# A change to a kernel

A Trainium2 kernel in Tile. Each change is traced through the code before it is run; then its result is given, and at the end why.

## The kernel

This version passes the check below. Parts that the changes do not touch are left out, as marked.

~~~python
import math
from contextlib import ExitStack
import numpy as np
import concourse.bass as bass
import concourse.tile as tile
from concourse import mybir
from concourse._compat import with_exitstack
F32 = mybir.dt.float32
AF = mybir.ActivationFunctionType
ALU = mybir.AluOpType
AX = mybir.AxisListType
PSUM = bass.MemoryType.PSUM
DRAM = bass.MemoryType.DRAM
P = 128
E = 256
H, D, K = 16, 16, 4
HG = 4
NG = H // HG
NF = D // 2
NX, FF = 8, 256
# ... lines 21 to 24 left out
NEG = -3.0e38
ROUND = 8388608.0
TWO_PI_HI = 6.28125
TWO_PI_LO = 2.0 * math.pi - TWO_PI_HI
PI_DOWN = 3.1415925
C_ID, C_TRI, C_BLK, C_CAUSAL, C_ROPE, C_END = 0, 128, 256, 384, 512, 512 + 3 * NF
# ... lines 31 to 55 left out
):
    nc = tc.nc
    N = x.shape[0]
    S = N // B
    NT = N // P
    TB = S // P
    NI = S // 512
    TPR = NT // 16
    CAP = math.ceil(N / NX)
    cpool = ctx.enter_context(tc.tile_pool(name="const", bufs=1))
    dpool = ctx.enter_context(tc.tile_pool(name="dram", bufs=1, space=DRAM))
    cst = cpool.tile([P, C_END], F32, name="cst")
    nc.sync.dma_start(out=cst, in_=consts)
    ident = cst[:, C_ID:C_TRI]
    tri = cst[:, C_TRI:C_BLK]
    blk = cst[:, C_BLK:C_CAUSAL]
    causal = cst[:, C_CAUSAL:C_ROPE]
    inv_f = cst[:, C_ROPE : C_ROPE + NF]
    cos_1 = cst[:, C_ROPE + NF : C_ROPE + 2 * NF]
    sin_1 = cst[:, C_ROPE + 2 * NF : C_END]
    ones = cpool.tile([P, P], F32, name="ones")
    nc.vector.memset(ones, 1.0)
    eps = cpool.tile([P, 1], F32, name="eps")
    nc.vector.memset(eps, EPS)
    half_pi = cpool.tile([P, 1], F32, name="half_pi")
    nc.vector.memset(half_pi, math.pi / 2)
    x_1 = [dpool.tile([S, E], F32, name=f"x_1_{b}") for b in range(B)]
    x_2 = [dpool.tile([S, E], F32, name=f"x_2_{b}") for b in range(B)]
    def rows(ap, t, n):
        return ap[t * P : (t + n) * P, :].rearrange("(t p) d -> p t d", p=P)
    def bcast(ap, shape):
        return ap.to_broadcast(shape)
    def norm_transposed(pool, psum, src, n, dst):
        stats = pool.tile([P, n, 6], F32, name="stats", tag="stats")
        mv = pool.tile([P, n, 2], F32, name="mv", tag="mv")
        for i in range(n):
            nc.vector.bn_stats(out=stats[:, i, :], in_=src[:, i, :])
            nc.vector.bn_aggr(out=mv[:, i, :], in_=stats[:, i, :])
        rstd = pool.tile([P, n], F32, name="rstd", tag="rstd")
        nc.scalar.activation(rstd, mv[:, :, 1], AF.Sqrt, bias=eps)
        nc.vector.reciprocal(rstd, rstd)
        for i in range(0, n, 2):
            xn = pool.tile([P, 2, E], F32, name="xn", tag="xn", bufs=2)
            ps = psum.tile([P, 2, 2 * P], F32, name="ps_t", tag="misc")
            for j in range(2):
                nc.vector.tensor_scalar(
                    xn[:, j, :], src[:, i + j, :], mv[:, i + j, 0:1], rstd[:, i + j : i + j + 1],
                    ALU.subtract, ALU.mult,
                )
                for c in range(2):
                    nc.tensor.transpose(
                        ps[:, c, j * P : (j + 1) * P], xn[:, j, c * P : (c + 1) * P], ident
                    )
            nc.scalar.copy(dst[:, :, i * P : (i + 2) * P], ps)
            yield
    def exclusive_scan(pool, src, n, w, tag):
# ... lines 112 to 115 left out
        while s < n:
            nxt = pool.tile([P, n, w], F32, name="scan", tag=tag, bufs=2)
# ... lines 118 to 122 left out
    def route(pool, psum, logits, score):
# ... lines 124 to 129 left out
        nc.vector.tensor_reduce(col, prob, AX.X, ALU.add)
        nc.vector.reciprocal(col, col)
        nc.vector.tensor_tensor(prob, prob, bcast(col.unsqueeze(2), full), ALU.mult)
        rank = pool.tile(full, F32, name="rank")
        before = pool.tile(full, F32, name="before")
        CH = min(16, NT)
        for c in range(0, NT, CH):
            pc = prob[:, c : c + CH, :]
            ahead = pool.tile([P, CH, NX, NX], F32, name="ahead", tag="ahead")
            for e in range(NX):
                nc.vector.tensor_tensor(
                    ahead[:, :, 0 : e + 1, e], bcast(pc[:, :, e : e + 1], [P, CH, e + 1]),
                    pc[:, :, 0 : e + 1], ALU.is_gt,
                )
                if e + 1 < NX:
                    nc.vector.tensor_tensor(
                        ahead[:, :, e + 1 : NX, e], bcast(pc[:, :, e : e + 1], [P, CH, NX - e - 1]),
                        pc[:, :, e + 1 : NX], ALU.is_ge,
                    )
            nc.vector.tensor_reduce(rank[:, c : c + CH, :], ahead, AX.X, ALU.add)
            nc.gpsimd.tensor_tensor(
                ahead, ahead, bcast(pc.unsqueeze(2), [P, CH, NX, NX]), ALU.mult
            )
            nc.vector.tensor_reduce(before[:, c : c + CH, :], ahead, AX.X, ALU.add)
        sel = pool.tile(full, F32, name="sel")
        nc.vector.tensor_scalar(sel, before, THRESHOLD, None, ALU.is_lt)
        nc.vector.tensor_scalar(rank, rank, 1.0, None, ALU.add)
        nc.vector.tensor_tensor(rank, prob, rank, ALU.subtract)
        nc.vector.tensor_tensor(rank, rank, sel, ALU.mult)
        nc.vector.tensor_scalar(sel, sel, 1.0, 1e9, ALU.subtract, ALU.mult)
        by_row = pool.tile([P, TPR, 16, NX], F32, name="by_row")
        nc.vector.tensor_tensor(
            by_row.rearrange("p g r e -> p r g e"), rank.rearrange("p (r g) e -> p r g e", g=TPR),
            sel.rearrange("p (r g) e -> p r g e", g=TPR), ALU.add,
        )
        ranked = pool.tile([P, TPR * P], F32, name="ranked")
        ps = psum.tile([P, 512], F32, name="ps_r", tag="misc")
        for g in range(TPR):
            nc.tensor.transpose(
                ps[:, g * P : (g + 1) * P], by_row[:, g].rearrange("p r e -> p (r e)"), ident
            )
        nc.vector.tensor_copy(ranked, ps[:, 0 : TPR * P])
        least = pool.tile([P, 1], F32, name="least", tag="least", bufs=2)
        nc.vector.memset(least, -8.0)
        mask = pool.tile([P, TPR * P], F32, name="mask")
        for i in range(28):
            step = 8.0 * 2.0**-i
            tried = pool.tile([P, 1], F32, name="tried", tag="tried", bufs=2)
            nc.vector.tensor_scalar(tried, least, step, None, ALU.add)
            count = pool.tile([P, 1], F32, name="count", tag="count", bufs=2)
            nc.vector.tensor_scalar(mask, ranked, tried, None, ALU.is_ge, ALU.add, accum_out=count)
            ps = psum.tile([P, 512], F32, name="ps_c", tag="misc")
            nc.tensor.matmul(ps[:, 0:1], lhsT=blk, rhs=count, start=True, stop=True)
            rise = pool.tile([P, 1], F32, name="rise", tag="rise", bufs=2)
            nc.vector.tensor_scalar(rise, ps[:, 0:1], CAP - 0.5, step, ALU.is_ge, ALU.mult)
            nxt = pool.tile([P, 1], F32, name="least", tag="least", bufs=2)
            nc.vector.tensor_tensor(nxt, least, rise, ALU.add)
            least = nxt
        above = pool.tile(full, F32, name="above")
        equal = pool.tile(full, F32, name="equal")
        count = pool.tile([P, 1], F32, name="count", tag="count", bufs=2)
        for op, dst in ((ALU.is_gt, above), (ALU.is_ge, equal)):
            if op == ALU.is_gt:
                nc.vector.tensor_scalar(mask, ranked, least, None, op, ALU.add, accum_out=count)
            else:
                nc.vector.tensor_scalar(mask, ranked, least, None, op)
            ps = psum.tile([P, TPR, P], F32, name="ps_m", tag="misc")
            for g in range(TPR):
                nc.tensor.transpose(ps[:, g, :], mask[:, g * P : (g + 1) * P], ident)
            nc.vector.tensor_copy(
                dst.rearrange("p (r g) e -> p g r e", g=TPR),
                ps.rearrange("p g (r e) -> p g r e", e=NX),
            )
        nc.vector.tensor_tensor(equal, equal, above, ALU.subtract)
        ps = psum.tile([P, 512], F32, name="ps_c", tag="misc")
        nc.tensor.matmul(ps[:, 0:1], lhsT=blk, rhs=count, start=True, stop=True)
        room = pool.tile([P, 1], F32, name="room")
        nc.vector.tensor_scalar(room, ps[:, 0:1], -1.0, float(CAP), ALU.mult, ALU.add)
        room_e = pool.tile([P, NX], F32, name="room_e")
        nc.vector.tensor_scalar(room_e, ident[:, 0:NX], room, None, ALU.mult)
        ps = psum.tile([P, 512], F32, name="ps_c", tag="misc")
        nc.tensor.matmul(ps[:, 0:NX], lhsT=ones, rhs=room_e, start=True, stop=True)
        nc.vector.tensor_copy(room_e, ps[:, 0:NX])
        ps = psum.tile([P, NT, NX], F32, name="ps_s", tag="misc")
        nc.tensor.matmul(ps, lhsT=ones, rhs=equal, start=True, stop=True)
        earlier = exclusive_scan(pool, ps, NT, NX, "scan_e")
        ps = psum.tile([P, NT, NX], F32, name="ps_s", tag="misc")
        nc.tensor.matmul(ps, lhsT=tri, rhs=equal, start=True, stop=True)
        nc.vector.tensor_tensor(earlier, ps, earlier, ALU.add)
        nc.vector.tensor_tensor(earlier, earlier, bcast(room_e.unsqueeze(1), full), ALU.is_lt)
        nc.vector.tensor_tensor(equal, equal, earlier, ALU.mult)
        nc.vector.tensor_tensor(above, above, equal, ALU.add)
        nc.vector.scalar_tensor_tensor(score, prob, 0.5, above, ALU.mult, ALU.mult)
    def experts(source, sink):
        with tc.tile_pool(name="ffn", bufs=1) as pool, tc.tile_pool(
            name="ffn_misc", bufs=2, space=PSUM
        ) as psum:
            w1 = pool.tile([P, 2, NX * FF], F32, name="w1")
            w2 = pool.tile([P, 2, NX, E], F32, name="w2")
            wg = pool.tile([P, 2, NX], F32, name="wg")
            xs = pool.tile([P, NT, E], F32, name="xs")
            xnT = pool.tile([P, 2, N], F32, name="xnT")
            score = pool.tile([P, NT, NX], F32, name="score")
            nc.scalar.dma_start(out=wg, in_=w_gate.rearrange("(c p) e -> p c e", p=P))
            for t in range(0, NT, 4):
                nc.sync.dma_start(out=xs[:, t : t + 4, :], in_=source(t, 4))
            nc.scalar.dma_start(out=w1, in_=w_1.rearrange("(c p) f -> p c f", p=P))
            nc.scalar.dma_start(out=w2, in_=w_2.rearrange("(c p) e d -> p c e d", p=P))
            with tc.tile_pool(name="route", bufs=1) as rpool, tc.tile_pool(
                name="route_ps", bufs=1, space=PSUM
            ) as rpsum:
                logits = rpsum.tile([P, NT, NX], F32, name="logits")
                for t in range(0, NT, 4):
                    for _ in norm_transposed(
                        rpool, psum, xs[:, t : t + 4, :], 4, xnT[:, :, t * P : (t + 4) * P]
                    ):
                        pass
                    for i in range(t, t + 4):
                        for c in range(2):
                            nc.tensor.matmul(
                                logits[:, i, :], lhsT=xnT[:, c, i * P : (i + 1) * P],
                                rhs=wg[:, c, :], start=c == 0, stop=c == 1,
                            )
                route(rpool, psum, logits, score)
            with tc.tile_pool(name="hid", bufs=3) as hpool, tc.tile_pool(
                name="hid_ps", bufs=3, space=PSUM
            ) as hpsum:
                def hidden(t, e):
                    hT = hpool.tile([P, 2, 512], F32, name="hT")
                    for f in range(2):
                        ph = hpsum.tile([P, 512], F32, name="ph")
                        at = e * FF + f * P
                        for c in range(2):
                            nc.tensor.matmul(
                                ph, lhsT=w1[:, c, at : at + P],
                                rhs=xnT[:, c, t * P : t * P + 512], start=c == 0, stop=c == 1,
                            )
                        nc.scalar.activation(hT[:, f, :], ph, AF.Gelu)
                    return hT
                def output(t, e, hT):
                    for i in range(0, 4, 2):
                        po = hpsum.tile([P, 2, E], F32, name="po")
                        for j in range(2):
                            at = (i + j) * P
                            for f in range(2):
                                nc.tensor.matmul(
                                    po[:, j, :], lhsT=hT[:, f, at : at + P], rhs=w2[:, f, e, :],
                                    start=f == 0, stop=f == 1,
                                )
                        for j in range(2):
                            at = t + i + j
                            nc.vector.scalar_tensor_tensor(
                                xs[:, at, :], po[:, j, :], score[:, at, e : e + 1], xs[:, at, :],
                                ALU.mult, ALU.add,
                            )
                    if e == NX - 1:
                        nc.sync.dma_start(out=sink(t, 4), in_=xs[:, t : t + 4, :])
                units = [(t, e) for t in range(0, NT, 4) for e in range(NX)]
                last = None
                for t, e in units:
                    hT = hidden(t, e)
                    if last is not None:
                        output(*last)
                    last = (t, e, hT)
# ... lines 294 to 342 stand in the diff
                            ps[:, j, 0:GW], lhsT=xnT[:, c, (t + j) * P : (t + j + 1) * P],
                            rhs=wa[:, c, g, :], start=c == 0, stop=c == 1,
                        )
                nc.scalar.copy(
                    qk[:, :, t : t + 2, :].rearrange("p s t w -> p t s w"),
# ... lines 348 to 355 stand in the diff
                )
                yield
            n3 = node.rearrange("p t h k -> p (t h) k")
            s3 = [P, TB * HG, K]
            one = pool.tile([P, TB * HG], F32, name="one", tag="one")
# ... lines 361 to 376 stand in the diff
            nc.vector.tensor_scalar(base, pos, ROUND, None, ALU.add)
            nc.vector.tensor_scalar(base, base, ROUND, None, ALU.subtract)
            nc.vector.tensor_tensor(over, base, pos, ALU.is_gt)
            nc.vector.tensor_tensor(base, base, over, ALU.subtract)
# ... lines 381 to 604 stand in the diff
    experts(lambda t, n: rows(x_2[t // TB], t % TB, n), lambda t, n: rows(out, t, n))
def build(nc, B, S, arrays):
    args = [
        nc.dram_tensor(n, a.shape, mybir.dt.from_np(a.dtype), kind="ExternalInput").ap()
        for n, a in arrays.items()
    ]
    args.append(nc.dram_tensor("out", (B * S, E), F32, kind="ExternalOutput").ap())
    with tile.TileContext(nc) as tc:
        macaron_kernel(tc, *args, B)
def layouts(L0_attn_x, L0_attn_Wq, L0_attn_Wk, L0_attn_Wv, L0_attn_Wr, L0_attn_Wo,
            L0_ffn_gate_w, L0_ffn_w1, L0_ffn_w2):
    a = np.ascontiguousarray
    x = np.asarray(L0_attn_x)
    groups = [
        np.asarray(w).reshape(E, NG, -1) for w in (L0_attn_Wq, L0_attn_Wk, L0_attn_Wv, L0_attn_Wr)
    ]
    return {
        "x": a(x.reshape(-1, E)),
        "w_att": a(np.concatenate(groups, axis=2)),
        "w_o": a(L0_attn_Wo),
        "w_gate": a(np.asarray(L0_ffn_gate_w).T),
        "w_1": a(np.asarray(L0_ffn_w1).transpose(2, 0, 1).reshape(E, NX * FF)),
        "w_2": a(np.asarray(L0_ffn_w2).transpose(2, 0, 1)),
        "consts": constants(),
    }
def kernel(**inputs):
    import concourse.bacc as bacc
    from concourse.bass_utils import run_bass_kernel_spmd
    B, S, _ = inputs["L0_attn_x"].shape
    arrays = layouts(**inputs)
    nc = bacc.Bacc("TRN2", target_bir_lowering=False, num_devices=1)
    build(nc, B, S, arrays)
    r = run_bass_kernel_spmd(nc, [arrays], core_ids=[0])
    return r.results[0]["out"].reshape(B, S, E)
~~~

## The check

Each version is built for the chip and then run in the instruction-level simulator with its race detector on. The run must end, and the outputs must be finite and agree with the reference within bounds. A version can fail by a data race, a semaphore race, a deadlock, NaN or inf, wrong values, a read of memory that it has not written, or a refusal by the build. The simulator fills memory that was never written with NaN and refuses most reads of bytes that still belong to an earlier tile. Tile gives a tile its slot at its first write; tiles of one tag take their slots in the order in which the code first writes them, while other ready work may be reordered; a deadlock over slots is found when the kernel is built.

## Change 1, to the kernel above

~~~diff
--- before.py
+++ after.py
@@ -294,49 +294,85 @@
                 output(*last)
     def attention():
         pool = actx.enter_context(tc.tile_pool(name="att", bufs=1))
-        ps_sc = actx.enter_context(tc.tile_pool(name="ps_sc", bufs=3, space=PSUM))
-        ps_po = actx.enter_context(tc.tile_pool(name="ps_po", bufs=1, space=PSUM))
-        ps_mi = actx.enter_context(tc.tile_pool(name="ps_mi", bufs=1, space=PSUM))
+        ps_rg = actx.enter_context(tc.tile_pool(name="ps_rg", bufs=5, space=PSUM))
+        ps_ac = actx.enter_context(tc.tile_pool(name="ps_ac", bufs=1, space=PSUM))
         wa = pool.tile([P, 2, NG, GW], F32, name="wa")
         wo = pool.tile([P, 2, E], F32, name="wo")
         nc.scalar.dma_start(out=wa, in_=w_att.rearrange("(c p) g w -> p c g w", p=P))
         nc.scalar.dma_start(out=wo, in_=w_o.rearrange("(c p) d -> p c d", p=P))
         slot_q = pool.tile([P, 4, HG, 32], F32, name="slot_q")
         slot_k = pool.tile([P, 4, HG, 32], F32, name="slot_k")
-        slot_n = pool.tile([P, 4, HG, 32], F32, name="slot_n")
         slot_m = pool.tile([P, 4, HG, 32], F32, name="slot_m")
-        for s in (slot_q, slot_k, slot_n, slot_m):
+        for s in (slot_q, slot_k, slot_m):
             nc.gpsimd.memset(s, 0.0)
         nc.gpsimd.memset(slot_k[:, :, :, 0:1], 1.0)
-        acc = ps_po.tile([P, 512], F32, name="acc")
-        nc.vector.memset(acc, 0.0)
+        acc = [ps_ac.tile([P, 512], F32, name=f"acc_{p}") for p in range(2)]
+        den = ps_ac.tile([P, 512], F32, name="den")
+        nc.vector.memset(den, 0.0)
         seqs = {}
-        def transposed(slot, tag, bufs, copy):
-            ps = ps_mi.tile([P, 512], F32, name="ps_t", tag="misc")
-            for i in range(4):
-                nc.tensor.transpose(
-                    ps[:, i * P : (i + 1) * P], slot[:, i].rearrange("p h w -> p (h w)"), ident
-                )
-            dst = pool.tile([P, 512], F32, name=tag, tag=tag, bufs=bufs)
-            copy(dst, ps)
-            return dst
+        outs = {}
+        def bank(name):
+            return ps_rg.tile([P, 512], F32, name=name, tag="ring")
+        def layer_norm(b):
+            xnT = pool.tile([P, 2, S], F32, name="xnT", tag="xnT")
+            seqs[b] = xnT
+            stats = pool.tile([P, TB, 6], F32, name="stats", tag="stats")
+            mv = pool.tile([P, TB, 2], F32, name="mv", tag="mv")
+            rstd = pool.tile([P, TB], F32, name="rstd", tag="rstd")
+            def read(t):
+                xs = pool.tile([P, 4, E], F32, name="xs", tag="xs", bufs=2)
+                nc.sync.dma_start(out=xs, in_=rows(x_1[b], t, 4))
+                return xs
+            nxt = read(0)
+            yield
+            yield
+            for t in range(TB):
+                if t % 4 == 0:
+                    xs, nxt = nxt, read((t + 4) % TB)
+                nc.vector.bn_stats(out=stats[:, t, :], in_=xs[:, t % 4, :])
+                nc.vector.bn_aggr(out=mv[:, t, :], in_=stats[:, t, :])
+                if t % 2:
+                    yield
+            nc.scalar.activation(rstd, mv[:, :, 1], AF.Sqrt, bias=eps)
+            nc.vector.reciprocal(rstd, rstd)
+            yield
+            made = []
+            def turn():
+                t, xn = made.pop(0)
+                ps = bank("ps_t").rearrange("p (c n) -> p c n", c=2)
+                for j in range(2):
+                    for c in range(2):
+                        nc.tensor.transpose(
+                            ps[:, c, j * P : (j + 1) * P], xn[:, j, c * P : (c + 1) * P], ident
+                        )
+                nc.scalar.copy(xnT[:, :, t * P : (t + 2) * P], ps)
+            for t in range(0, TB, 2):
+                if t % 4 == 0:
+                    xs, nxt = nxt, read(t + 4) if t + 4 < TB else None
+                xn = pool.tile([P, 2, E], F32, name="xn", tag="xn", bufs=2)
+                for j in range(2):
+                    nc.vector.tensor_scalar(
+                        xn[:, j, :], xs[:, t % 4 + j, :], mv[:, t + j, 0:1],
+                        rstd[:, t + j : t + j + 1], ALU.subtract, ALU.mult,
+                    )
+                made.append((t, xn))
+                yield
+                if len(made) > 1:
+                    turn()
+            yield
+            turn()
+            yield
         def prepare(b, g, u):
             if g == 0:
-                xs = pool.tile([P, TB, E], F32, name="xs", tag="xs", bufs=2)
-                xnT = pool.tile([P, 2, S], F32, name="xnT", tag="xnT")
-                seqs[b] = xs, xnT
-                for t in range(0, TB, 4):
-                    nc.sync.dma_start(out=xs[:, t : t + 4, :], in_=rows(x_1[b], t, 4))
-                yield
-                yield from norm_transposed(pool, ps_mi, xs, TB, xnT)
-            xs, xnT = seqs[b]
-            qk = pool.tile([P, 2, TB, HG * D], F32, name="qk", tag="qk")
-            v = pool.tile([P, TB, HG, D + 1], F32, name="v", tag="v", bufs=2)
-            node = pool.tile([P, TB, HG, K], F32, name="node", tag="node")
-            nc.gpsimd.memset(v[:, :, :, D : D + 1], 1.0)
+                yield from layer_norm(b)
+            xnT = seqs[b]
             w = HG * D
+            qk = pool.tile([P, 2, TB, w], F32, name="qk", tag="qk")
+            v = pool.tile([P, TB, HG, D], F32, name="v", tag="v")
+            node = pool.tile([P, TB, HG, K], F32, name="node", tag="node", bufs=2)
+            share = pool.tile([P, TB, HG, K], F32, name="share", tag="share", bufs=2)
             for t in range(0, TB, 2):
-                ps = ps_mi.tile([P, 2, 256], F32, name="ps_a", tag="misc")
+                ps = bank("ps_a").rearrange("p (t w) -> p t w", t=2)
                 for j in range(2):
                     for c in range(2):
                         nc.tensor.matmul(
@@ -348,8 +384,7 @@
                     ps[:, :, 0 : 2 * w].rearrange("p t (s w) -> p t s w", s=2),
                 )
                 nc.scalar.copy(
-                    v[:, t : t + 2, :, 0:D],
-                    ps[:, :, 2 * w : 3 * w].rearrange("p t (h d) -> p t h d", h=HG),
+                    v[:, t : t + 2].rearrange("p t h d -> p t (h d)"), ps[:, :, 2 * w : 3 * w]
                 )
                 nc.scalar.copy(
                     node[:, t : t + 2].rearrange("p t h k -> p t (h k)"), ps[:, :, 3 * w : GW]
@@ -361,16 +396,19 @@
             nc.vector.tensor_reduce(one, n3, AX.X, ALU.max)
             nc.vector.tensor_tensor(n3, n3, bcast(one.unsqueeze(2), s3), ALU.subtract)
             nc.scalar.activation(n3, n3, AF.Exp)
+            yield
             nc.vector.tensor_reduce(one, n3, AX.X, ALU.add)
             nc.vector.reciprocal(one, one)
             nc.vector.tensor_tensor(n3, n3, bcast(one.unsqueeze(2), s3), ALU.mult)
             yield
+            nc.gpsimd.tensor_scalar(share, node, 1e-8, 1.0, ALU.add, ALU.mult)
             flat = node.rearrange("p t h k -> p t (h k)")
-            ps = ps_mi.tile([P, 2, TB, HG * K], F32, name="ps_n", tag="misc")
+            ps = bank("ps_n")[:, 0 : 2 * TB * HG * K].rearrange("p (s t w) -> p s t w", s=2, t=TB)
             nc.tensor.matmul(ps[:, 0], lhsT=ones, rhs=flat, start=True, stop=True)
             nc.tensor.matmul(ps[:, 1], lhsT=tri, rhs=flat, start=True, stop=True)
             pos = exclusive_scan(pool, ps[:, 0], TB, HG * K, "scan_p")
             nc.vector.tensor_tensor(pos, ps[:, 1], pos, ALU.add)
+            yield
             nc.vector.tensor_scalar(pos, pos, 0.0, MAX_POS, ALU.max, ALU.min)
             base = pool.tile([P, TB, HG * K], F32, name="base", tag="base")
             over = pool.tile([P, TB, HG * K], F32, name="over", tag="over")
@@ -381,224 +419,373 @@
             nc.vector.tensor_tensor(over, pos, base, ALU.subtract)
             nc.vector.tensor_tensor(over, over, flat, ALU.mult)
             yield
+            n1 = 8 * HG * K
+            n2 = 8 * HG
+            wide = [P, n1, NF]
+            thin = [P, n2, NF]
+            both = [P, n2, 2, NF]
+            cos_b = bcast(cos_1.unsqueeze(1), thin)
+            sin_b = bcast(sin_1.unsqueeze(1), thin)
+            angles = []
             for half in range(0, TB, 8):
-                n1 = 8 * HG * K
-                wide = [P, n1, NF]
                 tr = slice(half, half + 8)
                 base_h = base[:, tr, :].rearrange("p t c -> p (t c)").unsqueeze(2)
+                ang = pool.tile(wide, F32, name="ang", tag="ang", bufs=2)
+                turn = pool.tile(wide, F32, name="turn", tag="turn", bufs=2)
+                nc.vector.tensor_tensor(
+                    ang, bcast(base_h, wide), bcast(inv_f.unsqueeze(1), wide), ALU.mult
+                )
+                yield
+                nc.vector.tensor_scalar(turn, ang, 0.5 / math.pi, ROUND, ALU.mult, ALU.add)
+                nc.vector.tensor_scalar(turn, turn, ROUND, None, ALU.subtract)
+                yield
+                nc.vector.scalar_tensor_tensor(ang, turn, -TWO_PI_HI, ang, ALU.mult, ALU.add)
+                yield
+                nc.vector.scalar_tensor_tensor(ang, turn, -TWO_PI_LO, ang, ALU.mult, ALU.add)
+                yield
+                nc.gpsimd.tensor_scalar(ang, ang, PI_DOWN, -PI_DOWN, ALU.min, ALU.max)
+                angles.append((ang, turn))
+            yield
+            trigs = []
+            for ang, turn in angles:
+                nc.scalar.activation(turn, ang, AF.Abs)
+                nc.scalar.activation(ang, ang, AF.Sin)
+                nc.scalar.activation(turn, turn, AF.Sin, bias=half_pi, scale=-1.0)
+                trigs.append((turn, ang))
+            yield
+            def turned_by(s, half, cw, sw, eng):
+                tr = slice(half, half + 8)
+                z = qk[:, s, tr, :].rearrange("p t (h a f) -> p (t h) a f", a=2, f=NF)
+                turned = pool.tile(both, F32, name="turned", tag=f"turned{s}")
+                eng.tensor_tensor(turned[:, :, 0, :], z[:, :, 1, :], sw[:, :, 0, :], ALU.mult)
+                eng.tensor_tensor(turned[:, :, 1, :], z[:, :, 0, :], sw[:, :, 1, :], ALU.mult)
+                yield
+                eng.tensor_tensor(z, z, cw, ALU.mult)
+                yield
+                eng.tensor_tensor(z, z, turned, ALU.add)
+                yield
+            for half, (cs, sn) in zip(range(0, TB, 8), trigs):
+                tr = slice(half, half + 8)
                 node_h = flat[:, tr, :].rearrange("p t c -> p (t c)").unsqueeze(2)
                 over_h = over[:, tr, :].rearrange("p t c -> p (t c)").unsqueeze(2)
-                ang = pool.tile(wide, F32, name="ang", tag="ang")
-                turn = pool.tile(wide, F32, name="turn", tag="turn")
-                nc.vector.tensor_tensor(
-                    ang, bcast(base_h, wide), bcast(inv_f.unsqueeze(1), wide), ALU.mult
-                )
-                nc.vector.tensor_scalar(turn, ang, 0.5 / math.pi, ROUND, ALU.mult, ALU.add)
-                nc.vector.tensor_scalar(turn, turn, ROUND, None, ALU.subtract)
-                nc.vector.scalar_tensor_tensor(ang, turn, -TWO_PI_HI, ang, ALU.mult, ALU.add)
-                nc.vector.scalar_tensor_tensor(ang, turn, -TWO_PI_LO, ang, ALU.mult, ALU.add)
-                nc.vector.tensor_scalar(ang, ang, PI_DOWN, -PI_DOWN, ALU.min, ALU.max)
-                yield
-                sn = pool.tile(wide, F32, name="sn", tag="sn")
-                cs = pool.tile(wide, F32, name="cs", tag="cs")
-                nc.scalar.activation(turn, ang, AF.Abs)
-                nc.scalar.activation(sn, ang, AF.Sin)
-                nc.scalar.activation(cs, turn, AF.Sin, bias=half_pi, scale=-1.0)
-                yield
-                n2 = 8 * HG
                 sums = []
                 for trig in (cs, sn):
                     for weight in (node_h, over_h):
                         prod = pool.tile(wide, F32, name="prod", tag="prod", bufs=2)
-                        nc.gpsimd.tensor_tensor(prod, trig, bcast(weight, wide), ALU.mult)
-                        got = pool.tile([P, n2, NF], F32, name="got", tag=f"got{len(sums)}")
-                        nc.vector.tensor_reduce(
-                            got, prod.rearrange("p (h k) f -> p h f k", k=K), AX.X, ALU.add
+                        by = nc.gpsimd if weight is node_h else nc.vector
+                        by.tensor_tensor(prod, trig, bcast(weight, wide), ALU.mult)
+                        yield
+                        four = prod.rearrange("p (h k) f -> p h (k f)", k=K)
+                        nc.gpsimd.tensor_tensor(
+                            four[:, :, 0 : 2 * NF], four[:, :, 0 : 2 * NF],
+                            four[:, :, 2 * NF : 4 * NF], ALU.add,
+                        )
+                        got = pool.tile(thin, F32, name="got", tag=f"got{len(sums)}")
+                        nc.gpsimd.tensor_tensor(
+                            got, four[:, :, 0:NF], four[:, :, NF : 2 * NF], ALU.add
                         )
                         sums.append(got)
                         yield
                 c_p, c_f, s_p, s_f = sums
-                thin = [P, n2, NF]
-                both = [P, n2, 2, NF]
                 cw = pool.tile(both, F32, name="cw", tag="cw")
                 sw = pool.tile(both, F32, name="sw", tag="sw")
-                a = pool.tile(thin, F32, name="a", tag="a")
-                d = pool.tile(thin, F32, name="d", tag="d")
-                cos_b = bcast(cos_1.unsqueeze(1), thin)
-                sin_b = bcast(sin_1.unsqueeze(1), thin)
-                nc.vector.tensor_tensor(a, c_f, cos_b, ALU.mult)
-                nc.vector.tensor_tensor(d, s_f, sin_b, ALU.mult)
-                nc.vector.tensor_tensor(a, a, d, ALU.subtract)
-                nc.vector.tensor_tensor(cw[:, :, 0, :], a, c_p, ALU.add)
-                nc.vector.tensor_copy(cw[:, :, 1, :], cw[:, :, 0, :])
-                nc.vector.tensor_tensor(a, s_f, cos_b, ALU.mult)
-                nc.vector.tensor_tensor(d, c_f, sin_b, ALU.mult)
-                nc.vector.tensor_tensor(a, a, d, ALU.add)
-                nc.vector.tensor_tensor(sw[:, :, 1, :], a, s_p, ALU.add)
+                prod = pool.tile(wide, F32, name="prod", tag="prod", bufs=2)
+                a, d, e, f = (prod[:, i * n2 : (i + 1) * n2, :] for i in range(4))
+                nc.gpsimd.tensor_tensor(a, c_f, cos_b, ALU.mult)
+                nc.gpsimd.tensor_tensor(d, s_f, sin_b, ALU.mult)
+                nc.vector.tensor_tensor(e, s_f, cos_b, ALU.mult)
+                nc.vector.tensor_tensor(f, c_f, sin_b, ALU.mult)
+                yield
+                nc.gpsimd.tensor_tensor(a, a, d, ALU.subtract)
+                nc.gpsimd.tensor_tensor(cw[:, :, 0, :], a, c_p, ALU.add)
+                nc.vector.tensor_tensor(e, e, f, ALU.add)
+                nc.vector.tensor_tensor(sw[:, :, 1, :], e, s_p, ALU.add)
+                yield
+                nc.gpsimd.tensor_copy(cw[:, :, 1, :], cw[:, :, 0, :])
                 nc.vector.tensor_scalar(sw[:, :, 0, :], sw[:, :, 1, :], -1.0, None, ALU.mult)
                 yield
-                for s in range(2):
-                    z = qk[:, s, tr, :].rearrange("p t (h a f) -> p (t h) a f", a=2, f=NF)
-                    turned = pool.tile(both, F32, name="turned", tag="turned")
-                    nc.vector.tensor_tensor(turned[:, :, 0, :], z[:, :, 1, :], sw[:, :, 0, :], ALU.mult)
-                    nc.vector.tensor_tensor(turned[:, :, 1, :], z[:, :, 0, :], sw[:, :, 1, :], ALU.mult)
-                    nc.vector.tensor_tensor(z, z, cw, ALU.mult)
-                    nc.vector.tensor_tensor(z, z, turned, ALU.add)
+                for _ in zip(turned_by(0, half, cw, sw, nc.vector),
+                             turned_by(1, half, cw, sw, nc.gpsimd)):
                     yield
                 for t in range(half, half + 8, 4):
-                    for s, slot, tag, bufs in ((0, slot_q, "qT", 6), (1, slot_k, "kT", 6)):
+                    for s, slot, tag in ((0, slot_q, "qT"), (1, slot_k, "kT")):
                         nc.gpsimd.tensor_copy(
                             slot[:, :, :, 1 : D + 1].rearrange("p t h d -> p (t h) d"),
                             qk[:, s, t : t + 4, :].rearrange("p t (h d) -> p (t h) d", d=D),
                         )
-                        u[tag].append(transposed(slot, tag, bufs, nc.scalar.copy))
                         yield
-                    for to, of in ((0, 2), (2, 0)):
-                        nc.gpsimd.tensor_copy(
-                            slot_n[:, :, to : to + 2, 0:K], node[:, t : t + 4, of : of + 2, :]
-                        )
-                    u["nT"].append(transposed(slot_n, "nT", 6, nc.scalar.copy))
-                    yield
-            u["v"] = v
-        def maxima(u, ib, step):
-            top = pool.tile([P, 4, HG, NI], F32, name="top", tag="top", bufs=2)
-            nc.gpsimd.memset(top, NEG)
-            q = u["qT"][ib]
-            for i in range(4):
-                t = 4 * ib + i
-                for pair in range(0, HG, 2):
-                    for c in range(ib + 1):
-                        n = 512 if c < ib else (i + 1) * P
-                        sc = ps_sc.tile([P, 2, 512], F32, name="sc", tag="sc")
-                        for j in range(2):
-                            r = slice(32 * (pair + j), 32 * (pair + j) + D + 1)
-                            nc.tensor.matmul(
-                                sc[:, j, 0:n], lhsT=q[r, i * P : (i + 1) * P], rhs=u["kT"][c][r, 0:n],
-                                start=True, stop=True,
+                        yield
+                        ps = bank("ps_t")
+                        for i in range(4):
+                            nc.tensor.transpose(
+                                ps[:, i * P : (i + 1) * P],
+                                slot[:, i].rearrange("p h w -> p (h w)"), ident,
                             )
-                        if c == ib:
-                            diag = sc[:, :, n - P : n]
-                            nc.vector.tensor_tensor(
-                                diag, diag, bcast(causal.unsqueeze(1), [P, 2, P]), ALU.add
-                            )
-                        nc.vector.tensor_reduce(
-                            top[:, i, pair : pair + 2, c], sc[:, :, 0:n], AX.X, ALU.max
-                        )
-                        step()
+                        dst = pool.tile([P, 512], F32, name=tag, tag=tag, bufs=8 if s else 7)
+                        nc.scalar.copy(dst, ps)
+                        u[tag].append(dst)
+                        yield
+            u["v"], u["share"], u["node"] = v, share, node
+            yield from weighted(u, 0)
+            u["ready"] = True
+        def weighted(u, t):
+            vn = pool.tile([P, 4, HG, K * D], F32, name="vn", tag="vn", bufs=5)
+            shape = [P, 4 * HG, K, D]
+            nc.gpsimd.tensor_tensor(
+                vn.rearrange("p t h (k d) -> p (t h) k d", k=K),
+                bcast(u["v"][:, t : t + 4].rearrange("p t h d -> p (t h) d").unsqueeze(2), shape),
+                bcast(
+                    u["share"][:, t : t + 4].rearrange("p t h k -> p (t h) k").unsqueeze(3), shape
+                ),
+                ALU.mult,
+            )
+            u["vn"].append(vn)
+            yield
+        def scores(u, ib, jt, pair):
+            off = max(0, jt - 4 * ib) * P
+            q, k = u["qT"][ib], u["kT"][jt // 4]
+            js = slice((jt % 4) * P, (jt % 4 + 1) * P)
+            out = []
+            for j in range(2):
+                r = slice(32 * (2 * pair + j), 32 * (2 * pair + j) + D + 1)
+                sc = bank("sc")
+                nc.tensor.matmul(
+                    sc[:, off:512], lhsT=k[r, js], rhs=q[r, off:512], start=True, stop=True
+                )
+                out.append(sc)
+            return off, out
+        def weights(made, u, ib, jt, pair):
+            off, tiles = made
+            for j in range(2):
+                ex = pool.tile([P, 512], F32, name="ex", tag="ex", bufs=8)
+                nc.scalar.activation(
+                    ex[:, off:512], tiles[j][:, off:512], AF.Exp, scale=D**-0.5
+                )
+                if jt >= 4 * ib:
+                    diag = ex[:, off : off + P]
+                    nc.gpsimd.affine_select(
+                        out=diag, in_=diag, pattern=[[1, P]], compare_op=ALU.is_ge,
+                        fill=0.0, base=0, channel_multiplier=-1,
+                    )
+                u["ex"][2 * pair + j] = ex
+        def summed(u, ib, jt, pair, ex):
+            off = max(0, jt - 4 * ib) * P
+            for j in range(2):
+                nc.tensor.matmul(
+                    acc[pair][64 * j : 64 * j + 64, off:512], lhsT=u["vn"][jt // 4][:, jt % 4, 2 * pair + j, :],
+                    rhs=ex[2 * pair + j][:, off:512], start=jt == 0, stop=jt == 4 * ib + 3,
+                )
+        def summed_weights(u, ib, jt, ex):
+            off = max(0, jt - 4 * ib) * P
+            for h in range(HG):
+                nc.tensor.matmul(
+                    den[32 * h : 32 * h + K, off:512], lhsT=u["share"][:, jt, h, :],
+                    rhs=ex[h][:, off:512], start=jt == 0, stop=jt == 4 * ib + 3,
+                )
+        def maximum(u, ib, i, c, pair):
+            n = 512 if c < ib else (i + 1) * P
+            q, k = u["qT"][ib], u["kT"][c]
+            made = []
+            for j in range(2):
+                h = 2 * pair + j
+                r = slice(32 * h, 32 * h + D + 1)
+                sc = bank("mx")
+                nc.tensor.matmul(
+                    sc[:, 0:n], lhsT=q[r, i * P : (i + 1) * P], rhs=k[r, 0:n], start=True, stop=True
+                )
+                made.append(sc)
+            for j in range(2):
+                h, sc = 2 * pair + j, made[j]
+                if c == ib:
+                    diag = sc[:, n - P : n]
+                    nc.vector.tensor_tensor(diag, diag, causal, ALU.add)
+                nc.vector.tensor_reduce(
+                    u["top"][ib][:, i, h, c : c + 1], sc[:, 0:n], AX.X, ALU.max
+                )
+        def negated(u, ib):
             nc.vector.tensor_reduce(
                 slot_m[:, :, :, 0].rearrange("p t h -> p (t h)"),
-                top.rearrange("p t h c -> p (t h) c"), AX.X, ALU.max, negate=True,
+                u["top"][ib][:, :, :, 0 : ib + 1].rearrange("p t h c -> p (t h) c"),
+                AX.X, ALU.max, negate=True,
             )
-            ps = ps_mi.tile([P, 512], F32, name="ps_t", tag="misc")
+            yield
+            yield
+            ps = bank("ps_t")
             for i in range(4):
                 nc.tensor.transpose(
                     ps[:, i * P : (i + 1) * P], slot_m[:, i].rearrange("p h w -> p (h w)"), ident
                 )
+            q = u["qT"][ib]
             nc.vector.tensor_tensor(q, ps, q, ALU.add)
-        def attend(u, ib, step):
-            q, n_q = u["qT"][ib], u["nT"][ib]
-            for jt in range(4 * ib + 4):
-                off = max(0, jt - 4 * ib) * P
-                k, n_k = u["kT"][jt // 4], u["nT"][jt // 4]
-                js = slice((jt % 4) * P, (jt % 4 + 1) * P)
-                for pair in range(0, HG, 2):
-                    sc = ps_sc.tile([P, 2, 512], F32, name="sc", tag="sc")
-                    nw = ps_sc.tile([P, 2, 512], F32, name="nw", tag="sc")
-                    for j in range(2):
-                        r = slice(32 * (pair + j), 32 * (pair + j) + D + 1)
+            u["asked"].add(ib)
+            yield
+        def normalise(u, ib):
+            of = [pool.tile([P, 512], F32, name="oT", tag="oT", bufs=3) for _ in range(3)]
+            nc.scalar.copy(of[0], acc[0])
+            nc.vector.tensor_copy(of[1], acc[1])
+            nc.scalar.copy(of[2], den)
+            yield
+            yield
+            nq = u["node"][:, 4 * ib : 4 * ib + 4]
+            part = []
+            for n, t in ((2, of[2]), (0, of[0]), (1, of[1])):
+                ps = bank("ps_o")
+                for i in range(4):
+                    nc.tensor.transpose(
+                        ps[:, i * P : (i + 1) * P], t[:, i * P : (i + 1) * P], ident
+                    )
+                if n == 2:
+                    tot = pool.tile([P, 4 * HG, K], F32, name="tot", tag="tot")
+                    nc.vector.tensor_tensor(
+                        tot, ps.rearrange("p (t w) -> p t w", w=32)[:, :, 0:K],
+                        nq.rearrange("p t h k -> p (t h) k"), ALU.mult,
+                    )
+                    rec = pool.tile([P, 4 * HG], F32, name="rec", tag="rec", bufs=2)
+                    nc.vector.tensor_reduce(rec, tot, AX.X, ALU.add)
+                    nc.vector.reciprocal(rec, rec)
+                    yield
+                    continue
+                by_node = pool.tile([P, 4, 2 * K, D], F32, name="by_node", tag="by_node")
+                nc.vector.tensor_tensor(
+                    by_node, ps.rearrange("p (t k d) -> p t k d", t=4, d=D),
+                    bcast(
+                        nq[:, :, 2 * n : 2 * n + 2, :].rearrange("p t h k -> p t (h k)").unsqueeze(3),
+                        [P, 4, 2 * K, D],
+                    ),
+                    ALU.mult,
+                )
+                yield
+                four = by_node.rearrange("p t (h k) d -> p (t h) (k d)", k=K)
+                nc.gpsimd.tensor_tensor(
+                    four[:, :, 0 : 2 * D], four[:, :, 0 : 2 * D], four[:, :, 2 * D : 4 * D], ALU.add
+                )
+                one = pool.tile([P, 8, D], F32, name="sum_n", tag="sum_n", bufs=2)
+                nc.gpsimd.tensor_tensor(one, four[:, :, 0:D], four[:, :, D : 2 * D], ALU.add)
+                yield
+                at = u["g"] * HG * D + n * 2 * D
+                nc.gpsimd.tensor_tensor(
+                    outs[u["b"], ib][:, :, at : at + 2 * D].rearrange(
+                        "p t (h d) -> p t h d", d=D
+                    ),
+                    one.rearrange("p (t h) d -> p t h d", h=2),
+                    bcast(
+                        rec.rearrange("p (t h) -> p t h", h=HG)[:, :, 2 * n : 2 * n + 2].unsqueeze(3),
+                        [P, 4, 2, D],
+                    ),
+                    ALU.mult,
+                )
+                yield
+        def project(b, ib):
+            o = outs.pop((b, ib))
+            xs = pool.tile([P, 4, E], F32, name="xs_o", tag="xs_o")
+            nc.sync.dma_start(out=xs, in_=rows(x_1[b], 4 * ib, 4))
+            for t in range(0, 4, 2):
+                ps = bank("ps_p").rearrange("p (t c n) -> p t c n", t=2, c=2)
+                for j in range(2):
+                    for c in range(2):
+                        nc.tensor.transpose(
+                            ps[:, j, c, :], o[:, t + j, c * P : (c + 1) * P], ident
+                        )
+                oc = pool.tile([P, 2, 2, P], F32, name="oc", tag="oc", bufs=2)
+                nc.scalar.copy(oc, ps)
+                yield
+                ps = bank("ps_w").rearrange("p (t e) -> p t e", t=2)
+                for j in range(2):
+                    for c in range(2):
                         nc.tensor.matmul(
-                            sc[:, j, off:512], lhsT=k[r, js], rhs=q[r, off:512], start=True, stop=True
+                            ps[:, j, :], lhsT=oc[:, j, c, :], rhs=wo[:, c, :],
+                            start=c == 0, stop=c == 1,
                         )
-                    for j in range(2):
-                        at = 32 * ((pair + j + 2) % HG)
-                        r = slice(at, at + K)
-                        nc.tensor.matmul(
-                            nw[:, j, off:512], lhsT=n_k[r, js], rhs=n_q[r, off:512],
-                            start=True, stop=True,
-                        )
-                    ex = pool.tile([P, 2, 512], F32, name="ex", tag="ex", bufs=3)
-                    nc.scalar.activation(
-                        ex[:, :, off:512], sc[:, :, off:512], AF.Exp, scale=D**-0.5
-                    )
-                    if jt >= 4 * ib:
-                        diag = ex[:, :, off : off + P]
-                        nc.gpsimd.affine_select(
-                            out=diag, in_=diag, pattern=[[0, 2], [1, P]], compare_op=ALU.is_ge,
-                            fill=0.0, base=0, channel_multiplier=-1,
-                        )
-                    nc.vector.scalar_tensor_tensor(
-                        ex[:, :, off:512], nw[:, :, off:512], 1e-8, ex[:, :, off:512],
-                        ALU.add, ALU.mult,
-                    )
-                    for j in range(2):
-                        h = pair + j
-                        nc.tensor.matmul(
-                            acc[32 * h : 32 * h + D + 1, off:512], lhsT=u["v"][:, jt, h, :],
-                            rhs=ex[:, j, off:512], start=jt == 0, stop=jt == 4 * ib + 3,
-                        )
-                    step()
-        def normalise(u, ib, g):
-            oT = pool.tile([P, 512], F32, name="oT", tag="oT", bufs=2)
-            nc.scalar.copy(oT, acc)
-            ps = ps_mi.tile([P, 4, HG, 32], F32, name="ps_o", tag="misc")
-            for i in range(4):
-                nc.tensor.transpose(
-                    ps[:, i].rearrange("p h w -> p (h w)"), oT[:, i * P : (i + 1) * P], ident
-                )
-            den = pool.tile([P, 4, HG, 1], F32, name="den", tag="den", bufs=2)
-            nc.vector.reciprocal(den, ps[:, :, :, D : D + 1])
-            at = (g % 2) * HG * D
-            nc.vector.tensor_tensor(
-                u["o"][:, 4 * ib : 4 * ib + 4, at : at + HG * D].rearrange("p t (h d) -> p t h d", d=D),
-                ps[:, :, :, 0:D], bcast(den, [P, 4, HG, D]), ALU.mult,
-            )
-        def project(b, c, o, step):
-            xs, _ = seqs[b]
-            for t in range(0, TB, 2):
-                ps = ps_mi.tile([P, 2, P], F32, name="ps_p", tag="misc")
-                for j in range(2):
-                    nc.tensor.transpose(ps[:, j, :], o[:, t + j, :], ident)
-                oc = pool.tile([P, 2, P], F32, name="oc", tag="oc", bufs=2)
-                nc.scalar.copy(oc, ps)
-                ps = ps_mi.tile([P, 2, E], F32, name="ps_w", tag="misc")
-                for j in range(2):
-                    nc.tensor.matmul(ps[:, j, :], lhsT=oc[:, j, :], rhs=wo[:, c, :], start=True, stop=True)
                 nc.vector.tensor_tensor(xs[:, t : t + 2, :], ps, xs[:, t : t + 2, :], ALU.add)
-                step()
-            if c == 1:
-                for t in range(0, TB, 4):
-                    nc.sync.dma_start(out=rows(x_2[b], t, 4), in_=xs[:, t : t + 4, :])
-        def new():
-            return {"qT": [], "kT": [], "nT": []}
-        units = [(b, g) for b in range(B) for g in range(NG)]
-        u = new()
-        for _ in prepare(*units[0], u):
+                yield
+            nc.sync.dma_start(out=rows(x_2[b], 4 * ib, 4), in_=xs)
+        def unit(b, g):
+            return {"b": b, "g": g, "qT": [], "kT": [], "ex": {}, "asked": set(), "top": {},
+                    "vn": [], "ready": False}
+        units = [unit(b, g) for b in range(B) for g in range(NG)]
+        steps = [(u, ib, jt) for u in units for ib in range(NI) for jt in range(4 * ib + 4)]
+        left = {
+            pair: [
+                (u, ib, i, c) for u in units for ib in range(NI) for i in range(4)
+                for c in range(ib + 1)
+            ]
+            for pair in range(2)
+        }
+        to_do = {}
+        for pair in range(2):
+            for u, ib, i, c in left[pair]:
+                to_do[id(u), ib] = to_do.get((id(u), ib), 0) + 1
+        urgent, behind = [], []
+        def advance(queue):
+            while queue:
+                try:
+                    next(queue[0])
+                    return True
+                except StopIteration:
+                    queue.pop(0)
+            return False
+        def take(pair):
+            if not left[pair]:
+                return
+            u, ib, i, c = left[pair][0]
+            if not u["ready"]:
+                return
+            left[pair].pop(0)
+            if ib not in u["top"]:
+                u["top"][ib] = pool.tile([P, 4, HG, NI], F32, name="top", tag="top", bufs=4)
+            maximum(u, ib, i, c, pair)
+            to_do[id(u), ib] -= 1
+            if not to_do[id(u), ib]:
+                urgent.append(negated(u, ib))
+        def ask(u, ib):
+            while ib not in u["asked"]:
+                if to_do[id(u), ib]:
+                    for pair in range(2):
+                        if left[pair] and left[pair][0][:2] == (u, ib):
+                            take(pair)
+                else:
+                    advance(urgent)
+        for _ in prepare(units[0]["b"], units[0]["g"], units[0]):
             pass
-        o = None
-        for n, (b, g) in enumerate(units):
-            ahead, steps = new(), iter(())
-            if n + 1 < len(units):
-                steps = prepare(*units[n + 1], ahead)
-            if g % 2 == 0:
-                o = pool.tile([P, TB, 2 * HG * D], F32, name="o", tag="o")
-            u["o"] = o
-            seen = 0
-            def step():
-                nonlocal seen
-                seen += 1
-                if seen % 3 == 0:
-                    next(steps, None)
-            maxima(u, 0, step)
-            for ib in range(NI):
-                if ib + 1 < NI:
-                    maxima(u, ib + 1, step)
-                attend(u, ib, step)
-                normalise(u, ib, g)
-            for _ in steps:
-                pass
-            if g % 2 == 1:
-                project(b, g // 2, o, lambda: None)
-            u = ahead
+        begun = 1
+        ask(units[0], 0)
+        for n, (u, ib, jt) in enumerate(steps):
+            if ib == 0 and jt == 0:
+                for t in range(4, TB, 4):
+                    urgent.append(weighted(u, t))
+                if begun < len(units):
+                    w = units[begun]
+                    behind.append(prepare(w["b"], w["g"], w))
+                    begun += 1
+            if n == 0:
+                for pair in range(2):
+                    weights(scores(u, ib, jt, pair), u, ib, jt, pair)
+            ex = dict(u["ex"])
+            nxt = steps[n + 1] if n + 1 < len(steps) else None
+            if nxt is not None and nxt[2] == 0:
+                while not nxt[0]["ready"]:
+                    advance(behind)
+                ask(nxt[0], nxt[1])
+            for pair in range(2):
+                if nxt is not None:
+                    made = scores(*nxt, pair)
+                take(1 - pair)
+                if nxt is not None:
+                    weights(made, *nxt, pair)
+                summed(u, ib, jt, pair, ex)
+                if pair == 1:
+                    summed_weights(u, ib, jt, ex)
+                    if jt == 4 * ib + 3:
+                        if u["g"] == 0:
+                            outs[u["b"], ib] = pool.tile([P, 4, E], F32, name="o", tag="o", bufs=5)
+                        urgent.append(normalise(u, ib))
+                        if u["g"] == NG - 1:
+                            urgent.append(project(u["b"], ib))
+                if not advance(urgent):
+                    advance(behind)
+                advance(behind)
+        while advance(urgent) or advance(behind):
+            pass
     experts(lambda t, n: rows(x, t, n), lambda t, n: rows(x_1[t // TB], t % TB, n))
     with ExitStack() as actx:
         attention()
~~~

### Trace

1. Hunks, in order.
- Hunk 1: the PSUM pools become `ps_rg` (tag `ring`, 5 slots) and `ps_ac` (`acc_0`, `acc_1`, `den`). `slot_n` and the memset of `acc` go. `den` is memset. A new `layer_norm` streams `xs` (bufs=2). `v` loses its ones column. `node` and the new `share` get bufs=2.
- Hunk 2: the copy into `v` takes the new shape.
- Hunk 3: adds two yields, writes `share` on GpSimd, and takes `ps_n` from the ring.
- Hunk 4: the rotation is split over engines with `ang`/`turn` at bufs=2. `weighted`, `scores`, `weights`, `summed`, `summed_weights`, `maximum`, `negated`, `normalise` and `project` are new or rewritten. A scheduler with the queues `urgent` and `behind` replaces the old loop.

2. Sizes. B and S are not printed. `ps_n` needs 2·TB·16 ≤ 512, and `range(0, TB, 8)` needs a multiple of 8, so TB is 8 or 16. The `vn` bufs=5 and `kT` bufs=8 fit TB=16, NI=4, which is used below. PSUM takes 5 + 3 = 8 banks, exactly the eight there are.

3. SBUF per partition, in KiB, with GW = 3·64+16 = 208.
- wa 6.5, wo 2, slots 6, xnT 16, xs 8, xn 4, qk 8, v 4.
- node and share 4, scan, base and over about 4.
- ang, turn and prod 24, got 4, cw and sw 4, turned 4.
- qT 14, kT 16, vn 20, ex 16, oT 6, by_node 2, sum_n 1, o 20, xs_o 4, oc 4.
- Small tiles about 3, constants about 3.

The total is near 207 KiB against about 208 usable, so bytes are needed. The items above without scan/base/over and the small tiles are 197.5 KiB = 202240 B. scan 2048, base 1024 and over 1024 add 4096. Small tiles: stats 384, mv 128, rstd 64, one 256, top 4×256, tot 256, rec 2×64, together 2240. Constants: cst 536×4 = 2144, ones 512, eps and half_pi 8, together 2664. The sum is 211240 B against about 212,800, leaving about 1,600 B for padding. It fits narrowly; the bufs look sized to this limit.

4. Is never-written PSUM read? `summed` at jt=0 has off=0 and writes `acc[pair][64j:64j+64, 0:512]` with `start=True`, so both `acc` tiles are written whole. `den` is written on partitions 32h..32h+3 only, and `nc.vector.memset(den, 0.0)` covers the rest, which `nc.scalar.copy(of[2], den)` reads. Each group owns its own quadrants. The Trainium skill, PSUM — Partial Sum Buffer, states that groups in different quadrants of a bank are independent.

5. Row tiles. In `scores` and `maximum` each j takes its own `bank(...)`, so different row tiles write different banks. `summed` contracts over all 128 partitions and uses column tiles only.

6. Is `acc` restarted before `normalise` copies it? At jt = 4ib+3, pair 1, `urgent.append(normalise(u, ib))` is followed by a single `advance(urgent)`. The next step's pair 0 calls `summed(... start=jt == 0)` on `acc[0]`. So the copy is traced in time only if `normalise` is at the head of `urgent`, or if `ask` in the next step drains it. `ask` runs only when `nxt[2] == 0`, which is at the start of the last step of a block, before the append. The next step has `nxt` jt=1 and drains nothing. The queue contents decide.

7. The maximum lists. Per pair, a unit has 4·(ib+1) entries per block: 4, 8, 12, 16, matching its steps. Each step takes one entry per list: `take(1)` in pair 0 and `take(0)` in pair 1. The first `ask(units[0], 0)` consumes block 0 and runs `negated` up to `asked.add`; the generator stays queued at its last yield.

8. Unit 0, block 0, steps 0 to 3.
- Step 0: `urgent` is [neg0, w4, w8, w12]. Pair 0 pops neg0 and runs w4. Pair 1 pops w4 and runs w8.
- Step 1: w12 runs, and then the queue empties.
- Steps 0 to 2 take three block-1 entries per list.
- Step 3: `ask(u, 1)` takes the remaining five per list, appends neg1 and runs it to `asked`. Pair 0's advance pops neg1, and the queue is empty. In pair 1, `take(0)` yields a block-2 entry with `to_do` far from zero. `normalise` is at the head, so its copies are traced at once.

9. Middle and last blocks. In block 1, seven takes precede the last step, plus one from step 3, giving 8 of block 2's 12, and `ask` finishes them. Block 2 gives 1+11 = 12 of 16, and `ask` again finishes. After that `ask`, the takes go to the next unit's block 0 if it is `ready`. These lists then run ahead through block 3's 16 steps.

10. Can a `negated` land ahead of `normalise`? `to_do` reaches zero on `take(0)` in pair 1 when the lists move evenly. If that falls on the last step of a block, `urgent` is [negated, normalise], and the one advance runs `negated` instead.

11. When the next unit is ready. `prepare` for g>0 has 8 + about 5 + 11 + per half (8+3+3+2×2×4 = 30) ×2 + 1, about 86 yields. `behind` advances 2 to 4 times a step, about 3.3 on average, so readiness comes near step 26 to 28 of 40, inside block 3 (steps 24 to 39). From step r on, the next unit's block 0 ends at about r+3, and block 1 ends at about r+11. Step 39 is hit for r near 28. With `layer_norm` (about 22 more yields), r is near 33 to 36. Later units then carry a lead, which shifts the alignments. The count lies near the collision but is not pinned down by the printed lines, since yields in omitted lines and B also count.

12. Consequence of a collision: the next block's jt=0 matmul restarts `acc[0]`, and possibly more, before the copy is traced. Tile orders it as traced, so there is no race; on a chip the sums would be finite but wrong. `normalise` also needs about 10 advances and `project` 4; these fit the 8 to 32 advances per block, with block 0 (8 advances plus `ask`) the tightest, and `ask` drains the queue in order. A backlog still sits ahead of neg1, so it clears there unless neg1 was already asked through the lead. With a lead, `ask` returns at once. Block 0 of the next unit then starts with the rest of `normalise(u, 3)` (nine more advances), three `weighted` and possibly `negated`, against 7 advances before its own `normalise` is appended.

13. That case is reached. For r ≤ 28 neg1 is asked, or queued behind the backlog, only if still unasked. With r+11 ≤ 39 it is appended by step 39, ahead of `normalise(u, 3)`, so it is asked before step 3 of the next unit. For r > 28 it is appended during block 0, behind the backlog, and `ask` drains everything. So a fault arises for r ≤ 28, by collision or backlog, and step 11 puts r at 26 to 28. In the backlog case `weighted(u, 4)` also waits; `u["vn"][1]` is first needed at block 1, jt=4, by which time it has run.

14. Slots. `v` has one slot: the next `prepare` writes it after the urgent `weighted` reads, which have no dependence on it. `ex` holds 4 + 4 tiles in 8 slots. `ring` readers follow their writers closely. No cycle is evident.

15. Weighing. The likeliest first fault is the late copy of `acc` and `den` after a restart, which on a chip would read finite wrong values. It rests on an estimated readiness step. A space refusal or a slot deadlock is less likely. The forecast is wrong values.

Verdict before the run: it gives wrong values (chance of passing: 30 in 100).

### Result

The version deadlocked.

~~~text
DeadlockException: Deadlock detected!
Tile xs_o_11911 (needed by I-11912, InstDMACopy from kernel.py::681) is waiting for a slot of tag 'xs_o' (without tag= or offset=, a tile's tag is its name) of pool 'att' (bufs=1); all of that tag's slots are held by xs_o_11504.
Tile xn_11282 (needed by I-11283, InstTensorScalarPtr from kernel.py::354) is waiting for a slot of tag 'xn' (without tag= or offset=, a tile's tag is its name) of pool 'att' (bufs=2); all of that tag's slots are held by xn_11220, xn_11239.
Tile xs_11352 (needed by I-11353, InstDMACopy from kernel.py::324) is waiting for a slot of tag 'xs' (without tag= or offset=, a tile's tag is its name) of pool 'att' (bufs=2); all of that tag's slots are held by xs_11218, xs_11280.
Tile node_6860 (needed by I-6869, InstTensorCopy from kernel.py::389) is waiting for a slot of tag 'node' (without tag= or offset=, a tile's tag is its name) of pool 'att' (bufs=2); all of that tag's slots are held by node_4303, node_4694.
Tile sc_7005 (needed by I-7006, InstMatmult from kernel.py::552) is waiting for a slot of tag 'ring' of pool 'ps_rg' (bufs=5); all of that tag's slots are held by ps_a_6862, ps_a_6902, ps_a_6935, ps_a_6968, ps_a_6997.
If the tiles on a line above must be live at the same time, raise bufs= for their tag or give some of them another tag.
  line 823, in kernel: build(nc, B, S, arrays)
  line 799, in build: with tile.TileContext(nc) as tc:
~~~

## Trying a fix

The message's root is tag `node`, `bufs=2`: `node_6860`, likely unit 2's, finds `node_4303` and `node_4694` (units 0 and 1) held. At unit 1's first step `behind` starts `prepare` for unit 2 after only the second of nine `normalise` parts of unit 0's last block; the seventh still reads `u["node"]`. Five `ps_a` tiles await their node copies and fill `ring`, so `sc_7005` starves, and the `ps_o` banks freeing unit 0's node come later. The `xs_o`, `xn`, `xs` lines likely follow. The change's `urgent` backlog does this, and it also delays unit 1's block 0 `normalise` behind three `weighted`, after `acc` restarts. A repair must finish `urgent` before `prepare` begins and before each `normalise`; a third `node` slot would leave the second fault.

~~~diff
--- before.py
+++ after.py
@@ -754,4 +754,6 @@
                 for t in range(4, TB, 4):
                     urgent.append(weighted(u, t))
+                while advance(urgent):
+                    pass
                 if begun < len(units):
                     w = units[begun]
@@ -779,4 +781,6 @@
                         if u["g"] == 0:
                             outs[u["b"], ib] = pool.tile([P, 4, E], F32, name="o", tag="o", bufs=5)
+                        while advance(urgent):
+                            pass
                         urgent.append(normalise(u, ib))
                         if u["g"] == NG - 1:
~~~

Unit 0's node reads are now traced before unit 2's node write, so two slots suffice. `normalise` always heads `urgent` when appended, so `acc` and `den` are copied before the next block restarts them, and the three `oT` slots are already read. No bytes are added. `prepare` becomes ready earlier, but `qT` with 7 and `vn` with 5 still reuse finished tiles. The remaining risk is an unseen slot wait or a value bound that the deadlock hid. Chance of passing: 82 in 100.

The patched version passed the check.

The run confirms that draining `urgent` at both places removes the slot cycle; the patched version was not run on a chip. It cures the fault but orders more than needed: whole `project` bodies are drained too, which gives up their interleaving at those points. "A repair must finish `urgent`" is too strong: only the old `nq` reads and the copies of `acc` and `den` must be traced in time. Nor do all the `ps_o` banks come later: those of the third and fourth parts of `normalise` are traced before `sc_7005`. Five advances of `prepare` trace five `ps_a` tiles by pair 0 of unit 1's third step, and only the bank of the seventh part, which holds the last read of unit 0's node, comes after `sc_7005`. No run tested either drain alone.

## Why change 1 failed

The deciding rule is the check's own: tiles of one tag are first written in code order, so a bank wanted by the last reader of an old tile stands behind every bank traced earlier. Before the change the last read of `node` lay inside `prepare`.

On a chip the second fault is one of values: a read traced after `start=True` sees the new sum. The old loop called `normalise` directly after `attend`.

On a chip. The build stops while the instructions are being ordered, so no program exists and nothing reaches a chip.

The trace in hindsight. Step 14 went wrong: "`ring` readers follow their writers closely. No cycle is evident." It never tested `node`, whose last read had moved into `normalise`, although step 12 already held the facts: a `normalise` backlog at block 0, where `prepare` is queued. It also has the order for `v` wrong: at unit 0 the first advance of `prepare` writes the next `v` after `weighted(u, 4)` only, ahead of those for 8 and 12, and at unit 1, behind the backlog, it comes ahead of all three. That was harmless, since these need no `ring` slot.

Step 11 miscounted. Each `qT`/`kT` turn has three yields, so a half has 26. The parts before the halves have 8, 4 and 10, and with one in `weighted` the total is 75, not 86, so readiness comes before step 26. Every yield of `attention` is printed. Step 12 is one high: eight advances of `normalise` remain after its first, which still exceeds the 7 available.

The backlog case of steps 12 and 13, a late copy of `acc`, follows from the printed lines for TB=16, but step 15 ranked it above a fault met while building. No run showed it, because the build stopped first. In the patched version the drain before each `urgent.append(normalise(u, ib))` closes it.

To carry over. When interleaved generators start preparing a later unit, count for each tag the tiles live at that moment against `bufs`, using the last read as traced. Then check whether that last read needs a slot of a shared PSUM ring which the blocked writer's source tiles can fill first.
